# A change to a kernel

A Trainium2 kernel in raw Bass. Each change is traced through the code before it is run; then its result is given, and at the end why.

## The inputs

From the reference program:

~~~python
kernel_name = 'mk_prb_d1_jaxref_r4_c1c510'
~~~

The reference program's inputs, by name, type and shape:

~~~text
L0_attn_x: float32 [4, 512, 512]
L0_attn_ln1_g: float32 [512]
L0_attn_ln1_b: float32 [512]
L0_attn_ln2_g: float32 [512]
L0_attn_ln2_b: float32 [512]
L0_attn_tm_g: float32 [512]
L0_attn_tm_b: float32 [512]
L0_attn_time_decay: float32 [512]
L0_attn_time_first: float32 [512]
L0_attn_Wk: float32 [512, 512]
L0_attn_Wv: float32 [512, 512]
L0_attn_Wr: float32 [512, 512]
L0_attn_Wo: float32 [512, 512]
L0_attn_bo: float32 [512]
L0_attn_cm_g: float32 [512]
L0_attn_cm_b: float32 [512]
L0_attn_Wck: float32 [512, 2048]
L0_attn_Wcv: float32 [2048, 512]
L0_attn_Wcr: float32 [512, 512]
L0_ffn_Wq: float32 [512, 512]
L0_ffn_Wk: float32 [512, 512]
L0_ffn_Wv: float32 [512, 512]
L0_ffn_Wo: float32 [512, 512]
L0_ffn_w_ln1: float32 [512]
L0_ffn_w_ln2: float32 [512]
L0_ffn_Wr: float32 [8, 512]
L0_ffn_Wg: float32 [8, 1024, 512]
L0_ffn_Wu: float32 [8, 1024, 512]
L0_ffn_Wd: float32 [8, 512, 1024]
~~~

## The kernel

This version passes the check below. Parts that the changes do not touch are left out, as marked.

~~~python
from contextlib import ExitStack
import concourse.bass as bass
from concourse import mybir
F32 = mybir.dt.float32
F32R = mybir.dt.float32r
BF16 = mybir.dt.bfloat16
ALU = mybir.AluOpType
ACT = mybir.ActivationFunctionType
AX = mybir.AxisListType
P = 128
B, S, H = 4, 512, 512
TT = S // P
HC = H // P
# ... lines 14 to 37 left out
    return pe.matmul(out, lhsT=w_lo, rhs=x_hi, start=False, stop=last)
def time_mix_phase(nc, psum, ident, d):
    ZERO_PARTS = 32
    ZEROS = TILES * TILE * H // (B * ZERO_PARTS * P)
    assert ZEROS * B * ZERO_PARTS * P == TILES * TILE * H
    MOMENTS, AFFINE = 2 * TT + 2, 2 * TT
    STATS_A = 3 * MOMENTS + AFFINE
    STATS_C = 2 * MOMENTS + AFFINE
    with ExitStack() as ctx:
        def sb(name, shape, dt=F32):
            return ctx.enter_context(nc.sbuf_tensor("tm_" + name, shape, dt))
        def sem(name):
            return ctx.enter_context(nc.semaphore("tm_" + name))
        with ExitStack() as shared:
            w_stage = shared.enter_context(nc.sbuf_tensor("tm_w_stage", [P, 3, HC * H], F32))
        xn_res = sb("xn_res", [P, TT, H])
        t2 = sb("t2", [P, TT, H])
        xcT = sb("xcT", [P, HC, S])
        vmix_wide = xcT[:, 0, :].rearrange("p (m n) -> p m n", m=HC)
        w_hi = sb("w_hi", [P, 3, HC, H], F32R)
        w_lo = sb("w_lo", [P, 3, HC, H], F32R)
        wo = sb("wo", [P, HC, H])
        bo_row = sb("bo_row", [1, H])
        ones_row = sb("ones_row", [1, P])
        vecs = sb("vecs", [P, 8, HC])
        rows = sb("rows", [P, 4, H])
        one_minus_tf = sb("one_minus_tf", [P, HC])
        steps_left = sb("steps_left", [P, S])
        decay = sb("decay", [P, HC, S])
        x_in = sb("x_in", [P, TT, H])
        xn = sb("xn", [P, TT, H])
        t1 = sb("t1", [P, TT, H])
        xT = sb("xT", [P, HC, S + 2])
        x_hi = sb("x_hi", [P, HC, S], F32R)
        x_lo = sb("x_lo", [P, HC, S], F32R)
        mix = sb("mix", [P, HC, S])
        m_hi = sb("m_hi", [P, HC, S], F32R)
        m_lo = sb("m_lo", [P, HC, S], F32R)
        x2 = sb("x2", [P, TT, H])
        xc_hi = sb("xc_hi", [P, HC, S], F32R)
        xc_lo = sb("xc_lo", [P, HC, S], F32R)
        vmix = sb("vmix", [P, HC])
        A, C = 0, 1
        stats = sb("stats", [P, 2, TT, 6])
        mv = sb("mv", [P, 2, TT, 2])
        rstd = sb("rstd", [P, 2, TT])
        nmr = sb("nmr", [P, 2, TT])
        var_eps = sb("var_eps", [P, 2, TT])
        spare = sb("spare", [P, 8])
        minus_half = sb("minus_half", [P, TT])
        zeros = sb("zeros", [P, ZEROS])
        const_in = sem("const_in")
        w_in = sem("w_in")
        w_hi_ready = sem("w_hi_ready")
        w_lo_ready = sem("w_lo_ready")
        consts_ready = sem("consts_ready")
        steps_ready = sem("steps_ready")
        x_loaded = sem("x_loaded")
        stat = [sem("stat_a"), sem("stat_c")]
        rstd_ready = [sem("rstd_a_ready"), sem("rstd_c_ready")]
        xn_ready = sem("xn_ready")
        norm_ready = [sem("norm_a_ready"), sem("norm_c_ready")]
        x_turned = sem("x_turned")
        xc_turned = sem("xc_turned")
        x_split = sem("x_split")
        x_lo_ready = sem("x_lo_ready")
        mix_step = sem("mix_step")
        m_hi_ready = sem("m_hi_ready")
        m_lo_ready = sem("m_lo_ready")
        v_done = sem("v_done")
        vmix_step = sem("vmix_step")
        r_done = sem("r_done")
        r_ready = sem("r_ready")
        res_loaded = sem("res_loaded")
        x2_step = sem("x2_step")
        xc_hi_ready = sem("xc_hi_ready")
        xc_lo_ready = sem("xc_lo_ready")
        rc_done = sem("rc_done")
        rc_ready = sem("rc_ready")
        xn_out = sem("xn_out")
# ... lines 118 to 124 stand in the diff
        block = ctx.enter_context(nc.Block())
        @block.sync
        def _(sp):
            def load_x(b):
                sp.dma_start(x_in[:, :, :], d["x"][b].rearrange(tokens, p=P)).then_inc(x_loaded, 16)
            def xn_rows_out(b):
                sp.wait_ge(xn_ready, b * TT + TT)
                sp.dma_start(d["xn"][b].rearrange(tokens, p=P), xn[:, :, :]).then_inc(xn_out, 16)
            def xc_halves_out(b):
                sp.wait_ge(xc_hi_ready, b * HC + HC)
                sp.dma_start(d["xc_hi"][b], xc_hi[:, :, :].bitcast(F32)).then_inc(xc_out, 16)
                sp.wait_ge(xc_lo_ready, b * HC + HC)
                sp.dma_start(d["xc_lo"][b], xc_lo[:, :, :].bitcast(F32)).then_inc(xc_out, 16)
            def sequence(b, before, more, more2):
                sp.wait_ge(xn_out, b * 16 + 16)
                sp.dma_start(xn_res[:, :, :], d["xn"][b].rearrange(tokens, p=P)).then_inc(res_loaded, 16)
                if more:
                    xn_rows_out(b + 1)
                if more2:
                    load_x(b + 2)
                sp.dma_start(d["tiles_in"].rearrange("r h -> (r h)").rearrange(
                    "(b n p e) -> b p n e", b=B, n=ZERO_PARTS, p=P)[b],
                    zeros[:, :].unsqueeze(1).to_broadcast([P, ZERO_PARTS, ZEROS])).then_inc(w_in, 16)
                sp.wait_ge(x2_step, b * 2 * TT + 2 * TT)
                sp.dma_start(d["x2"][b].rearrange(tokens, p=P), x2[:, :, :]).then_inc(x2_out, 16)
                if before:
                    xc_halves_out(b - 1)
            load_x(0)
            sp.dma_start(vecs[:, :, :], d["vecs"]).then_inc(const_in, 16)
            for n in range(4):
                sp.dma_start(rows[:, n, :], d["rows"][n:n + 1, :].partition_broadcast(P)).then_inc(const_in, 16)
# ... lines 156 to 164 stand in the diff
            with sp.Fori(1, B - 2) as b:
                sequence(b, True, True, True)
            sequence(B - 2, True, True, False)
            sequence(B - 1, True, False, False)
            xc_halves_out(B - 1)
            sp.wait_ge(w_in, 16 * (3 + B))
            sp.wait_ge(xn_out, 16 * B)
            sp.wait_ge(x2_out, 16 * B)
            sp.wait_ge(xc_out, 32 * (B + 1))
            sp.wait_ge(rc_out, 16 * (B + 1))
        @block.gpsimd
        def _(pool):
            pool.iota(steps_left[:, :], [[-1, S]], base=S - 1, channel_multiplier=0,
                      allow_small_or_imprecise_dtypes=True).then_inc(steps_ready, 1)
            pool.memset(minus_half[:, :], -0.5).then_inc(steps_ready, 1)
            pool.wait_ge(steps_ready, 2)
            def inverse_root(chain, at):
                pool.wait_ge(stat[chain], at + 2 * TT + 1)
                pool.tensor_tensor(rstd[:, chain, :], var_eps[:, chain, :], minus_half[:, :],
                                   ALU.pow).then_inc(rstd_ready[chain], 1)
            def low(dst, src, hi, hi_ready, first, step, ready):
                for c in range(HC):
                    pool.wait_ge(hi_ready, first + step * (c + 1))
                    pool.tensor_tensor(dst[:, c, :], src(c), hi[:, c, :].bitcast(F32), ALU.subtract).then_inc(ready, 1)
            def low_x(b):
                low(x_lo, lambda c: xT[:, c, 1:S + 1], x_hi, x_split, b * 2 * HC, 2, x_lo_ready)
            def low_mix(b):
                low(m_lo, lambda c: mix[:, c, :], m_hi, m_hi_ready, b * HC, 1, m_lo_ready)
            def low_xc(b, xcT):
                low(xc_lo, lambda c: xcT[:, c, :], xc_hi, xc_hi_ready, b * HC, 1, xc_lo_ready)
            def sequence(b, before, more):
                if before:
                    inverse_root(C, (b - 1) * STATS_C)
                if more:
                    inverse_root(A, (b + 1) * STATS_A)
                if before:
                    inverse_root(C, (b - 1) * STATS_C + MOMENTS + AFFINE)
                if more:
                    inverse_root(A, (b + 1) * STATS_A + MOMENTS)
                    inverse_root(A, (b + 1) * STATS_A + 2 * MOMENTS + AFFINE)
                if before:
                    low_xc(b - 1, xcT)
                if more:
                    low_x(b + 1)
                    low_mix(b + 1)
            inverse_root(A, 0)
            inverse_root(A, MOMENTS)
            inverse_root(A, 2 * MOMENTS + AFFINE)
            low_x(0)
            low_mix(0)
            sequence(0, False, True)
            with pool.Fori(1, B - 1) as b:
                sequence(b, True, True)
            sequence(B - 1, True, False)
            inverse_root(C, (B - 1) * STATS_C)
            inverse_root(C, (B - 1) * STATS_C + MOMENTS + AFFINE)
            low_xc(B - 1, mix)
        @block.scalar
        def _(act):
            def normed(dst, src, chain, at, ready):
                act.wait_ge(stat[chain], at + MOMENTS)
                for j in range(TT):
                    act.activation(dst[:, j, :], src[:, j, :], ACT.Identity, bias=nmr[:, chain, j:j + 1],
                                   scale=rstd[:, chain, j:j + 1]).then_inc(ready, 1)
            def norm_x(b):
                normed(xn, x_in, A, b * STATS_A, xn_ready)
            def norm_x1(b):
                normed(t1, t1, A, b * STATS_A + 2 * MOMENTS + AFFINE, norm_ready[A])
            def norm_x2(b):
                normed(t2, t2, C, b * STATS_C + MOMENTS + AFFINE, norm_ready[C])
            def split_x(b):
                for c in range(HC):
                    act.wait_ge(x_turned, b * HC + c + 1)
                    act.activation(xT[:, c, 1:S + 1], psum[c][:, :], ACT.Identity, bias=vecs[:, V_TMB, c:c + 1],
                                   scale=vecs[:, V_TMG, c:c + 1]).then_inc(x_split, 1)
                    act.activation(x_hi[:, c, :], psum[c][:, :], ACT.Identity, bias=vecs[:, V_TMB, c:c + 1],
                                   scale=vecs[:, V_TMG, c:c + 1]).then_inc(x_split, 1)
            def split_xc(b, xcT):
                act.wait_ge(xc_out, b * 32 + 32)
                for c in range(HC):
                    act.wait_ge(xc_turned, b * HC + c + 1)
                    act.activation(xcT[:, c, :], psum[HC + c][:, :], ACT.Identity, bias=vecs[:, V_CMB, c:c + 1],
                                   scale=vecs[:, V_CMG, c:c + 1])
                    act.activation(xc_hi[:, c, :], psum[HC + c][:, :], ACT.Identity, bias=vecs[:, V_CMB, c:c + 1],
                                   scale=vecs[:, V_CMG, c:c + 1]).then_inc(xc_hi_ready, 1)
            def high_mix(b):
                for c in range(HC):
                    act.wait_ge(mix_step, b * 2 * HC + 2 * c + 2)
                    act.activation(m_hi[:, c, :], mix[:, c, :], ACT.Copy).then_inc(m_hi_ready, 1)
            def gate_r(b, before):
                if before:
                    act.wait_ge(x2_out, b * 16)
                for j in range(TT):
                    act.wait_ge(r_done, b * R + j + 1)
                    act.activation(x2[:, j, :], psum[HC + j][:, :], ACT.Sigmoid).then_inc(r_ready, 1)
            def gate_rc(b, rc):
                for j in range(TT):
                    act.wait_ge(rc_done, b * TT + j + 1)
                    act.activation(rc[:, j, :], psum[HC + j][:, :], ACT.Sigmoid).then_inc(rc_ready, 1)
                act.wait_ge(rc_ready, b * TT + 2 * TT)
                act.dma_start(d["rc"][b].rearrange(tokens, p=P), rc[:, :, :]).then_inc(rc_out, 16)
            def sequence(b, before, more):
                if more:
                    norm_x(b + 1)
                if before:
                    norm_x2(b - 1)
                gate_r(b, before)
                if more:
                    norm_x1(b + 1)
                if before:
                    split_xc(b - 1, xcT)
                if more:
                    split_x(b + 1)
                    high_mix(b + 1)
                if before:
                    gate_rc(b - 1, xcT)
            norm_x(0)
            act.wait_ge(const_in, 16 * N_CONST)
            act.wait_ge(steps_ready, 2)
            for c in range(HC):
                act.activation(decay[:, c, :], steps_left[:, :], ACT.Exp,
                               scale=vecs[:, V_TD, c:c + 1]).then_inc(w_hi_ready, 1)
            for n in range(3):
                act.wait_ge(w_in, 16 * (n + 1))
                act.activation(w_hi[:, n, :, :].rearrange("p k n -> p (k n)"), w_stage[:, n, :],
                               ACT.Copy).then_inc(w_hi_ready, 1)
            norm_x1(0)
            split_x(0)
            high_mix(0)
            sequence(0, False, True)
            with act.Fori(1, B - 1) as b:
                sequence(b, True, True)
            sequence(B - 1, True, False)
            norm_x2(B - 1)
            split_xc(B - 1, mix)
            gate_rc(B - 1, mix)
        @block.vector
        def _(dve):
            def moments(chain, src, at, eps):
                for j in range(TT):
                    dve.bn_stats(stats[:, chain, j, :], src[:, j, :]).then_inc(stat[chain], 1)
                dve.wait_ge(stat[chain], at + TT)
                dve.memset(spare[:, 4:5], 0.0)
                for j in range(TT):
                    dve.bn_aggr(mv[:, chain, j, :], stats[:, chain, j, :]).then_inc(stat[chain], 1)
                dve.wait_ge(stat[chain], at + 2 * TT)
                dve.tensor_scalar(var_eps[:, chain, :], mv[:, chain, :, 1], eps, None, ALU.add).then_inc(stat[chain], 1)
            def scales(chain, at, turn):
                dve.wait_ge(rstd_ready[chain], turn + 1)
                dve.scalar_tensor_tensor(nmr[:, chain, :], mv[:, chain, :, 0], -1.0, rstd[:, chain, :], ALU.mult,
                                         ALU.mult).then_inc(stat[chain], 1)
                dve.wait_ge(stat[chain], at + MOMENTS)
            def affine_norm(chain, dst, src, row_g, row_b, at):
                for j in range(TT):
                    dve.scalar_tensor_tensor(dst[:, j, :], src[:, j, :], mv[:, chain, j, 0:1], rows[:, row_g, :],
                                             ALU.subtract, ALU.mult).then_inc(stat[chain], 1)
                for j in range(TT):
                    dve.wait_ge(stat[chain], at + j + 1)
                    dve.scalar_tensor_tensor(dst[:, j, :], dst[:, j, :], rstd[:, chain, j:j + 1], rows[:, row_b, :],
                                             ALU.mult, ALU.add).then_inc(stat[chain], 1)
                dve.wait_ge(stat[chain], at + 2 * TT)
            def first_moments_x(b, before):
                dve.wait_ge(x_loaded, b * 16 + 16)
                if before:
                    dve.wait_ge(xn_out, b * 16)
                moments(A, x_in, b * STATS_A, LN_EPS)
            def norm_xn(b):
                at = b * STATS_A + MOMENTS
                dve.wait_ge(xn_ready, b * TT + TT)
                moments(A, xn, at, LN12_EPS)
                scales(A, at, b * 3 + 1)
                affine_norm(A, t1, xn, R_G1, R_B1, at + MOMENTS)
                moments(A, t1, at + MOMENTS + AFFINE, LN12_EPS)
                scales(A, at + MOMENTS + AFFINE, b * 3 + 2)
            def first_moments_x2(b):
                moments(C, x2, b * STATS_C, LN12_EPS)
            def norm_x2(b):
                at = b * STATS_C
                scales(C, at, b * 2)
                affine_norm(C, t2, x2, R_G2, R_B2, at + MOMENTS)
                moments(C, t2, at + MOMENTS + AFFINE, LN12_EPS)
            def mixed(b):
                for c in range(HC):
                    dve.wait_ge(x_split, b * 2 * HC + 2 * c + 2)
                    dve.tensor_scalar(mix[:, c, :], xT[:, c, 1:S + 1], vecs[:, V_TF, c:c + 1], None,
                                      ALU.mult).then_inc(mix_step, 1)
                    dve.wait_ge(mix_step, b * 2 * HC + 2 * c + 1)
                    dve.scalar_tensor_tensor(mix[:, c, :], xT[:, c, 0:S], one_minus_tf[:, c:c + 1], mix[:, c, :],
                                             ALU.mult, ALU.add).then_inc(mix_step, 1)
            def time_sums(b, before):
                for m in range(HC):
                    dve.wait_ge(v_done, b * HC + m + 1)
                    if m:
                        dve.wait_ge(vmix_step, b * (HC + 1) + m)
                    dve.tensor_tensor_reduce(steps_left[:, :], psum[m][:, :], decay[:, m, :], 1.0, 0.0, ALU.mult,
                                             ALU.add, vmix[:, m:m + 1]).then_inc(vmix_step, 1)
                dve.wait_ge(vmix_step, b * (HC + 1) + HC)
                if before:
                    dve.wait_ge(rc_out, b * 16)
                dve.tensor_copy(vmix_wide,
                                vmix[:, :].unsqueeze(2).to_broadcast([P, HC, P])).then_inc(vmix_step, 1)
            def residual(b):
                dve.wait_ge(r_done, b * R + R)
# ... lines 368 to 374 stand in the diff
                dve.wait_ge(x2_step, b * 2 * TT + 2 * TT)
            def sequence(b, before, more, more2):
                if more:
                    scales(A, (b + 1) * STATS_A, (b + 1) * 3)
                if before:
                    norm_x2(b - 1)
                time_sums(b, before)
                if before:
                    scales(C, (b - 1) * STATS_C + MOMENTS + AFFINE, (b - 1) * 2 + 1)
                if more:
                    norm_xn(b + 1)
                residual(b)
                first_moments_x2(b)
                if more2:
                    first_moments_x(b + 2, True)
                if more:
                    mixed(b + 1)
            dve.memset(ones_row[:, :], 1.0).then_inc(consts_ready, 1)
            for c in range(HC):
                dve.memset(xT[:, c, 0:1], 0.0).then_inc(consts_ready, 1)
            dve.memset(zeros[:, :], 0.0).then_inc(consts_ready, 1)
            for i, (sm, n) in enumerate(((xc_out, 32), (rc_out, 16), (rc_ready, TT))):
                dve.memset(spare[:, i:i + 1], 0.0).then_inc(sm, n)
            first_moments_x(0, False)
            scales(A, 0, 0)
            dve.wait_ge(const_in, 16 * N_CONST)
            dve.tensor_scalar(one_minus_tf[:, :], vecs[:, V_TF, :], -1.0, 1.0, ALU.mult,
# ... lines 402 to 413 stand in the diff
                sequence(b, True, True, True)
            sequence(B - 2, True, True, False)
            sequence(B - 1, True, False, False)
            dve.wait_ge(xc_turned, (B - 1) * HC)
            norm_x2(B - 1)
            scales(C, (B - 1) * STATS_C + MOMENTS + AFFINE, (B - 1) * 2 + 1)
        @block.tensor
        def _(pe):
            def turn(src, bank, done):
                for c in range(HC):
                    for j in range(TT):
                        t = pe.transpose(psum[bank + c][:, j * P:(j + 1) * P], src[:, j, c * P:(c + 1) * P], ident)
                    t.then_inc(done, 1)
            def turn_x(b):
                pe.wait_ge(norm_ready[A], b * TT + TT)
                turn(t1, 0, x_turned)
            def turn_xc(b):
                pe.wait_ge(norm_ready[C], b * TT + TT)
                turn(t2, HC, xc_turned)
            def by_token(n, hi, lo, done):
                for j in range(TT):
                    for k in range(HC):
                        cols = slice(j * P, (j + 1) * P)
                        last = mm3(pe, psum[HC + j][:, :], hi[:, k, cols], lo[:, k, cols],
                                   w_hi[:, n, k, :], w_lo[:, n, k, :], k == 0, k == HC - 1)
                    last.then_inc(done, 1)
            def v(b):
                for m in range(HC):
                    for k in range(HC):
                        if m == 0:
                            pe.wait_ge(x_lo_ready, b * HC + k + 1)
                        if m == 0 and k == 0:
                            pe.wait_ge(x_split, b * 2 * HC + 2 * HC)
                        cols = slice(m * P, (m + 1) * P)
                        last = mm3(pe, psum[m][:, :], w_hi[:, 0, k, cols], w_lo[:, 0, k, cols],
                                   x_hi[:, k, :], x_lo[:, k, :], k == 0, k == HC - 1)
                    last.then_inc(v_done, 1)
            def r(b):
                pe.wait_ge(m_lo_ready, b * HC + HC)
                by_token(1, m_hi, m_lo, r_done)
            def time_row(b):
                pe.wait_ge(vmix_step, b * (HC + 1) + HC + 1)
                for m in range(HC):
                    pe.matmul(psum[0][:, :], lhsT=vmix_wide[:, m, :], rhs=wo[:, m, :], start=(m == 0), stop=False)
                pe.matmul(psum[0][:, :], lhsT=ones_row[:, :], rhs=bo_row[:, :], start=False,
                          stop=True).then_inc(r_done, 1)
            def rc(b):
# ... lines 461 to 468 stand in the diff
                if before:
                    pe.wait_ge(r_ready, b * TT + TT)
                    turn_xc(b - 1)
                if more:
                    pe.wait_ge(x2_step, b * 2 * TT + TT)
                    turn_x(b + 1)
                if before:
# ... lines 476 to 483 stand in the diff
            sequence(B - 1, True, False)
            pe.wait_ge(rc_ready, B * TT)
            turn_xc(B - 1)
            rc(B - 1)
def channel_mix_phase(nc, psum, d, routing, acc, stage, first_tile):
    WD = HC * CH
    WW = WD + CK * H
    STEPS = 2 * B
    TURNS = CHUNKS_CM // 2
    tokens = "(j p) h -> p j h"
    with ExitStack() as ctx:
        def sb(nm, shape, dt=F32):
            return ctx.enter_context(nc.sbuf_tensor("cm_" + nm, shape, dt))
        def sem(nm):
            return ctx.enter_context(nc.semaphore("cm_" + nm))
        x_hi = sb("x_hi", [P, HC, B, S + 2], F32R)
        x_lo = sb("x_lo", [P, HC, B, S + 2], F32R)
        w_hi = sb("w_hi", [P, 2, WW], F32R)
        w_lo = sb("w_lo", [P, 2, WW], F32R)
        relu = sb("relu", [P, CK, S])
        a = sb("a", [P, CK, S])
        a_hi = sb("a_hi", [P, 2, CK, S], F32R)
        a_lo = sb("a_lo", [P, 2, CK, S], F32R)
        gates = [sb(f"gate{n}", [P, TT, H]) for n in range(3)]
        rows = gates[2]
        spare = sb("spare", [P, 8])
        x_loaded = [sem(f"x_loaded{b}") for b in range(B)]
        stage_in = [sem(f"stage_in{u}") for u in range(2)]
        w_hi_ready = [sem(f"w_hi_ready{u}") for u in range(2)]
        w_lo_ready = [sem(f"w_lo_ready{u}") for u in range(2)]
        zeroed = sem("zeroed")
        up_done = sem("up_done")
        relu_ready = sem("relu_ready")
        a_full = sem("a_full")
        a_hi_ready = sem("a_hi_ready")
        a_lo_ready = sem("a_lo_ready")
        y_done = sem("y_done")
        y_free = sem("y_free")
        gate_in = [sem(f"gate_in{n}") for n in range(3)]
        gated = sem("gated")
        pre_added = sem("pre_added")
        first_in = sem("first_in")
        rows_loaded = sem("rows_loaded")
        sent = sem("sent")
        up_bank = psum[0:CK]
        y_bank = psum[2 * CK:2 * CK + TT]
        route = Router(nc, ctx, psum[2], psum[3], routing)
        block = ctx.enter_context(nc.Block())
        @block.sync
        def _(sp):
            def load(u, n):
                sp.dma_start(stage[:, u, :], d["w_cm"][n]).then_inc(stage_in[u], 16)
            sp.dma_start(route.rows_in, d["route"].rearrange("b p t -> p b t")).then_inc(route.loaded, 16)
            load(0, 0)
            for b in range(B):
                sp.dma_start(x_hi[:, :, b, 2:S + 2].bitcast(F32), d["xc_hi"][b]).then_inc(x_loaded[b], 16)
                sp.dma_start(x_lo[:, :, b, 2:S + 2].bitcast(F32), d["xc_lo"][b]).then_inc(x_loaded[b], 16)
                if b == 0:
                    load(1, 1)
            with sp.Fori(0, TURNS - 1) as it:
                for u in range(2):
                    sp.wait_ge(w_lo_ready[u], it + 1)
                    load(u, it * 2 + u + 2)
            first_x, first_w, gain = first_tile
            sp.wait_ge(sent, B * 32 * TT)
            sp.wait_ge(route.step, route.DONE)
            sp.dma_start(gain[:, :, :], d["vecs"]).then_inc(first_in, 16)
            e = sp.value_load(routing[1][0:1, 0:1], min_val=0, max_val=E - 1)
            for n in range(2 * B):
                if n >= 3:
                    sp.wait_ge((gated, pre_added)[(n - 3) % 2], (n - 3) // 2 * TT + TT)
                sp.dma_start(gates[n % 3][:, :, :],
                             d[("rc", "pre")[n % 2]][n // 2].rearrange(tokens, p=P)).then_inc(gate_in[n % 3], 16)
                if n == 2:
                    for u in range(2):
                        sp.wait_ge(w_lo_ready[u], TURNS)
                    sp.dma_start(first_x[:, :, :],
                                 d["tiles_in"][0:TILE, :].rearrange("(j p) h -> p j h", p=P)).then_inc(first_in, 16)
                    sp.dma_start(first_w[:, :], d["w_moe"][e * CHUNKS_E]).then_inc(first_in, 16)
            sp.wait_ge(first_in, 16 * 3)
# ... lines 564 to 620 left out
        def _(dve):
# ... lines 622 to 627 left out
            def split(u, n):
                dve.wait_ge(w_hi_ready[u], n + 1)
                dve.tensor_tensor(w_lo[:, u, :], stage[:, u, :], w_hi[:, u, :].bitcast(F32),
                                  ALU.subtract).then_inc(w_lo_ready[u], 1)
# ... lines 632 to 669 left out
        def _(pe):
            def up(g, s, n):
                u, b = (s // B) % 2, s % B
                if b == 0:
                    pe.wait_ge(w_lo_ready[u], n + 1)
# ... lines 675 to 716 left out
        self.before = sb("before", [P, P], BF16)
# ... lines 718 to 1081 left out
def attention_phase(nc, psum, ident, ident_bf, causal, causal_t, d):
    N_W = 3
# ... lines 1084 to 1103 left out
    with ExitStack() as ctx:
# ... lines 1105 to 1124 left out
        wo, xp, base, xT = (x[:, :, :] for x in shared(
            ("wo", [P, HC, H], F32), ("xp", [P, TT, H], F32), ("base", [P, TT, H], F32), ("xT", [P, HC, S], F32)))
        junk1, rows, x = wo, wo, xT
# ... lines 1128 to 1155 left out
        const_in = sem("const_in")
        w_in = {n: sem(f"w_in{n}") for n in range(1, N_W)}
# ... lines 1158 to 1160 left out
        w_lo_ready = sem("w_lo_ready")
# ... lines 1162 to 1197 left out
        res_loaded = sem("res_loaded")
# ... lines 1199 to 1217 left out
        def _(sp):
# ... lines 1219 to 1237 left out
            def residual(b):
                sp.wait_ge(turned_scores_done, b * HEADS + SETS)
                sp.dma_start(wo, d["w_at"][N_W].rearrange("p (k n) -> p k n", k=HC)).then_inc(wo_in, 16)
                sp.dma_start(xp, d["xn"][b].rearrange(tokens, p=P)).then_inc(res_loaded, 16)
                sp.wait_ge(turned_scores_done, b * HEADS + HEADS)
                sp.dma_start(base, d["x2"][b].rearrange(tokens, p=P)).then_inc(res_loaded, 16)
                sp.dma_start(x, d["x"][b].rearrange(tokens, p=P)).then_inc(res_loaded, 16)
# ... lines 1245 to 1253 left out
            sp.dma_start(vecs[:, :, :], d["vecs"]).then_inc(const_in, 16)
            sp.dma_start(wr[:, :, :], d["w_r"]).then_inc(const_in, 16)
            sp.dma_start(w_stage[:, 0, :], d["w_at"][0]).then_inc(const_in, 16)
            for n in range(1, N_W):
                sp.dma_start(w_stage[:, n, :], d["w_at"][n]).then_inc(w_in[n], 16)
# ... lines 1259 to 1282 left out
        def _(pool):
# ... lines 1284 to 1299 left out
            def tail(b):
                pool.wait_ge(res_loaded, b * 48 + 48)
# ... lines 1302 to 1311 left out
        def _(act):
# ... lines 1313 to 1376 left out
            def high_wo(b):
                act.wait_ge(wo_in, b * 16 + 16)
                for k in range(HC):
                    act.activation(wo_hi[:, k, :], wo[:, k, :], ACT.Copy).then_inc(wo_hi_ready, 1)
# ... lines 1381 to 1397 left out
            def high_w(n):
                if n:
                    act.wait_ge(w_in[n], 16)
                act.activation(w_hi[:, n, :, :].rearrange("p k n -> p (k n)"), w_stage[:, n, :],
                               ACT.Copy).then_inc(w_hi_ready, 1)
            act.wait_ge(const_in, 48)
# ... lines 1404 to 1407 left out
            act.wait_ge(w_lo_ready, N_W)
# ... lines 1409 to 1428 left out
        def _(dve):
# ... lines 1430 to 1442 left out
            def low_wo(b):
                for k in range(HC):
                    dve.wait_ge(wo_hi_ready, b * HC + k + 1)
                    dve.tensor_tensor(wo_lo[:, k, :], wo[:, k, :], wo_hi[:, k, :].bitcast(F32),
# ... lines 1447 to 1495 left out
            def residual(b):
                dve.wait_ge(res_loaded, b * 48 + 48)
# ... lines 1498 to 1529 left out
            def low_w(n):
                dve.wait_ge(w_hi_ready, n + 1)
                dve.tensor_tensor(w_lo[:, n, :, :].rearrange("p k n -> p (k n)"), w_stage[:, n, :],
                                  w_hi[:, n, :, :].rearrange("p k n -> p (k n)").bitcast(F32),
                                  ALU.subtract).then_inc(w_lo_ready, 1)
            mean(0, 0)
            low_w(0)
            dve.wait_ge(const_in, 48)
            dve.wait_ge(x_turned, HC)
            low(x_lo, 0, x_hi, x_hi_ready, x_lo_ready, 0, V_W1)
            for n in range(1, N_W):
                low_w(n)
            dve.wait_ge(w_lo_ready, N_W)
# ... lines 1543 to 1561 left out
        def _(pe):
# ... lines 1563 to 1661 left out
            def v(b):
                pe.wait_ge(k_lo_ready, b * HC + HC)
                by_token(x_hi, x_lo, w_hi[:, 2, :, :], w_lo[:, 2, :, :], 0, v_done)
# ... lines 1665 to 1683 left out
            pe.wait_ge(const_in, 48)
            pe.wait_ge(w_lo_ready, 1)
            q(0)
            pe.wait_ge(w_lo_ready, N_W)
# ... lines 1688 to 1747 left out
def kernel(**inputs):
# ... lines 1749 to 1763 left out
    arrays = {
        "x": g["attn_x"],
        "w_tm": np.stack([in_tiles(g["attn_" + n]) for n in ("Wv", "Wr", "Wcr", "Wo")]),
# ... lines 1767 to 1783 left out
~~~

## The check

Each version is built for the chip and then run in the instruction-level simulator with its race detector on. The run must end, and the outputs must be finite and agree with the reference within bounds. A version can fail by a data race, a semaphore race, a deadlock, NaN or inf, wrong values, a read of memory that it has not written, or a refusal by the build. The simulator fills memory that was never written with NaN and refuses most reads of bytes that still belong to an earlier tile. The race detector takes semaphore waits and drains, with what follows from them, as order. Queue order serves between TensorE's matmuls and transposes, except in the row-tile case below; on another engine it does not order a compute instruction's write after an earlier compute instruction's read, whatever the distance. It also counts as data races, when nothing orders them, two engines on one PSUM bank and 32-partition quadrant, reads included; two matmuls from different row tiles of one tiling mode into one bank and quadrant; and two Pool instructions in which different Q7 cores both read or both write the same 16 partitions, the cores being counted from each operand's start partition. A wait on an engine's compute instruction covers its earlier compute instructions. Most reads of SBUF or PSUM bytes last written under another tensor's name are refused, padding included.

## Change 1, to the kernel above

~~~diff
--- before.py
+++ after.py
@@ -118,7 +118,7 @@
         x2_out = sem("x2_out")
         xc_out = sem("xc_out")
         rc_out = sem("rc_out")
-        N_CONST = 7
+        N_CONST = 6
         CONSTS = HC + 3
         R = TT + 1
         tokens = "(j p) h -> p j h"
@@ -156,9 +156,10 @@
             sp.dma_start(bo_row[:, :], d["rows"][4:5, :]).then_inc(const_in, 16)
             for n in range(3):
                 sp.dma_start(w_stage[:, n, :], d["w_tm"][n]).then_inc(w_in, 16)
-            sp.dma_start(wo[:, :, :], d["w_tm"][3].rearrange("p (k n) -> p k n", k=HC)).then_inc(const_in, 16)
+            sp.dma_start(wo[:, :, :], d["w_tm"][3].rearrange("p (k n) -> p k n", k=HC)).then_inc(res_loaded, 16)
             xn_rows_out(0)
             load_x(1)
+            sp.wait_ge(res_loaded, 16)
             sp.wait_ge(consts_ready, CONSTS)
             sp.wait_ge(w_lo_ready, 3)
             sequence(0, False, True, True)
@@ -368,7 +369,7 @@
                 for j in range(TT):
                     dve.wait_ge(r_ready, b * TT + j + 1)
                     dve.tensor_tensor(x2[:, j, :], x2[:, j, :], psum[0][:, :], ALU.mult).then_inc(x2_step, 1)
-                dve.wait_ge(res_loaded, b * 16 + 16)
+                dve.wait_ge(res_loaded, b * 16 + 32)
                 for j in range(TT):
                     dve.wait_ge(x2_step, b * 2 * TT + j + 1)
                     dve.tensor_tensor(x2[:, j, :], x2[:, j, :], xn_res[:, j, :], ALU.add).then_inc(x2_step, 1)
@@ -402,12 +403,15 @@
                               ALU.add).then_inc(consts_ready, 1)
             dve.wait_ge(consts_ready, CONSTS)
             norm_xn(0)
-            for n in range(3):
+            def low_w(n):
                 dve.wait_ge(w_hi_ready, HC + n + 1)
                 dve.tensor_tensor(w_lo[:, n, :, :].rearrange("p k n -> p (k n)"), w_stage[:, n, :],
                                   w_hi[:, n, :, :].rearrange("p k n -> p (k n)").bitcast(F32),
                                   ALU.subtract).then_inc(w_lo_ready, 1)
+            low_w(0)
+            low_w(1)
             mixed(0)
+            low_w(2)
             first_moments_x(1, True)
             sequence(0, False, True, True)
             with dve.Fori(1, B - 2) as b:
@@ -461,8 +465,8 @@
                 pe.wait_ge(xc_lo_ready, b * HC + HC)
                 by_token(2, xc_hi, xc_lo, rc_done)
             def sequence(b, before, more):
-                v(b)
                 if before:
+                    v(b)
                     pe.wait_ge(rc_ready, b * TT)
                 r(b)
                 time_row(b)
@@ -476,8 +480,11 @@
                     rc(b - 1)
             pe.wait_ge(consts_ready, CONSTS)
             turn_x(0)
+            pe.wait_ge(w_lo_ready, 1)
+            v(0)
             pe.wait_ge(w_lo_ready, 3)
             pe.wait_ge(const_in, 16 * N_CONST)
+            pe.wait_ge(res_loaded, 16)
             sequence(0, False, True)
             with pe.Fori(1, B - 1) as b:
                 sequence(b, True, True)
~~~

### Trace

1. The hunks, in order.
 - `N_CONST` goes from 7 to 6. It scales the `const_in` waits on ACT, DVE and PE.
 - SP: the `wo` load now increments `res_loaded` instead of `const_in`, and `sp.wait_ge(res_loaded, 16)` is added before `sequence(0, ...)`.
 - DVE `residual(b)`: the wait on `res_loaded` goes from `b * 16 + 16` to `b * 16 + 32`.
 - DVE start: the weight loop becomes `low_w(n)`, and `low_w(2)` moves behind `mixed(0)`. It touches `w_stage`, `w_hi`, `w_lo`, `mix`, `w_lo_ready`, `mix_step`.
 - PE `sequence`: `v(b)` runs only when `before` is true.
 - PE start: `w_lo_ready >= 1` then `v(0)` come before the wait for 3, and a wait `res_loaded >= 16` is added. It touches banks 0 to 3 and `v_done`.

2. Count of `const_in`. The loads left on it are `vecs` (16), four `rows` (64) and `bo_row` (16), which is 96 = 16 * 6. ACT, DVE and PE all wait for `16 * N_CONST` = 96, so each still sees the full sum. `wo` is no longer covered by that wait. Its only printed reader in this phase is `time_row`, on PE, through `rhs=wo[:, m, :]`. PE waits `res_loaded >= 16` before `sequence(0, ...)`, which holds the first `time_row`, so `wo` is landed there.

3. Count of `res_loaded`. `wo` gives 16. Then `sequence(b)` gives 16 for each `xn_res` load: 32 after b = 0, 48 after b = 1, 80 after b = 3. `residual(b)` waits for 32, 48, 64, 80, which matches at the first, middle and last trips.
 Can the `xn_res` load supply part of the first 16, so that PE goes on with half of `wo`? The Trainium skill warns that two DMAs in flight on one semaphore can fill each other's count. SP executes `sp.wait_ge(res_loaded, 16)` before it issues the first `xn_res` load, so the two are never in flight together. Between sequences SP waits `x2_step >= b * 2 * TT + 2 * TT`, whose last increments follow DVE's wait for the matching `res_loaded` value, so the next load also starts alone.
 PE may reach its wait when the count is already 32. The value only rises and is never cleared here, so a wait for at least 16 still means that `wo` has landed.

4. DVE order and deadlock. DVE now runs `norm_xn(0)`, `low_w(0)`, `low_w(1)`, `mixed(0)`, `low_w(2)`. `mixed(0)` waits for `x_split` 2, 4, 6, 8. These come from ACT `split_x(0)`, which follows the decay, the three `w_hi` copies and `norm_x1(0)`. `split_x(0)` waits for `x_turned` 1 to 4 from PE `turn_x(0)`, which needs `consts_ready` 7 and `norm_ready[A]` 4. The seven are `ones_row` 1, `xT` 4, `zeros` 1, `one_minus_tf` 1, all incremented before `norm_xn(0)`. `turn_x(0)` is ahead of every weight wait on PE, so nothing in this chain needs `low_w(2)`.
 PE's `v(0)` needs `x_lo_ready` 1 to 4 from Pool `low_x(0)` and `x_split` 8, both available without `low_w(2)`. PE's wait for 3 then follows DVE's `mixed(0)`, which does not depend on `v(0)`. SP's waits on `consts_ready` and `w_lo_ready >= 3` also close. No cycle appears.

5. Operands of the early `v(0)`. It reads `w_hi[:, 0, ...]`, `w_lo[:, 0, ...]`, `x_hi`, `x_lo`. `w_lo_ready` 1 comes only from `low_w(0)`, which waited `w_hi_ready >= HC + 1` = 5, that is four decay increments plus the first weight. So both halves of weight 0 are complete. DVE writes `w_lo` slices 1 and 2 while PE runs, which are different bytes. `r(0)` uses slice 1 only after `w_lo_ready >= 3`.
 Banks 0 to 3: `turn_x(0)` wrote them and ACT read them in `split_x(0)`. `v(0)` waits for `x_split` 8 before its first matmul, which is the last of those reads. DVE `time_sums(0)` reads bank m only after `v_done >= m + 1`, while PE is on other banks. `r(0)` writes banks 4 to 7, and `time_row(0)` writes bank 0 after `vmix_step >= 5`, when DVE has read all four.

6. `v` per batch. `sequence(0, False, True)` skips it and the prologue has done it. `Fori(1, B - 1)` covers b = 1 and 2 and `sequence(B - 1, True, False)` covers 3. `v_done` ends at 16, as DVE expects. On later trips `v(b)` still stands before the `rc_ready` wait.

7. Shared bytes. `w_stage` is 3 * 2048 * 4 = 24 KiB, released before `xn_res`, `t2` and `xcT` of 8 KiB each are taken. If the allocator reuses in order, `xcT` lies on `w_stage[:, 2, :]`, and `vmix_wide` is its first 2 KiB.
 Does the write of `vmix_wide` in `time_sums(0)` still follow the read by `low_w(2)`? Formerly `v_done` implied `w_lo_ready >= 3`; now it implies only 1. Both accesses are on DVE, where queue order does not order a write after a read. Before the `tensor_copy` stands `dve.wait_ge(vmix_step, b * (HC + 1) + HC)`, on a DVE reduce issued after `low_w(2)`. A wait on an engine's compute instruction covers its earlier compute instructions, so `low_w(2)` is finished. ACT's read of slice 2 was waited for by `low_w(2)` through `w_hi_ready >= 7`.
 The `xn_res` load stands behind SP's `w_lo_ready >= 3`. `t2` is first written in `norm_x2(0)`, in DVE's `sequence(1)`, far behind such waits. Each alias is written under its new name before being read.

8. Other orders that the old PE wait carried. `time_sums(0)` writes `steps_left`, read by ACT for `decay`. DVE itself waited `w_hi_ready >= 5` in `low_w(0)`, covering those four activations and the `decay` values. `first_moments_x(1, True)` still follows `mixed(0)`, whose `x_split` waits cover ACT's `norm_x1(0)` reads of `nmr` and `rstd`, so later rewrites of `nmr`, `rstd` and `var_eps` stay ordered. `split_x(1)` overwrites `x_hi` only after `x_turned` from `turn_x(1)`, which follows `v(0)` on PE; the Trainium skill states that matmuls start and complete in program order.

9. Legality. No operand, shape or tensor is new. `low_w` holds the same instruction as the loop, and no space changes.

10. Weighing. No count, order or alias was found broken. The riskiest new access is the `vmix_wide` write over `w_stage[:, 2, :]` once `v_done` no longer implies `low_w(2)`; the `vmix_step` wait closes it. The second is the shared `res_loaded`, closed by SP's added wait. The forecast is a pass.

Verdict before the run: it passes the check (chance of passing: 90 in 100).

### Result

The version failed with a semaphore race.

~~~text
SemaphoreRace: Activation (I-336) waits for semaphore $102 tm_w_in >= 16, which can be met by SP (I-92) (incremented it to 16) and also by SP (I-94) (incremented it to 48): on hardware the wait may pass after either.
~~~

## Trying a fix

The message says ACT's wait `w_in` >= 16 can be met by I-92, which raises it to 16, or I-94, which raises it to 48. SP issues three `w_stage` loads on `w_in` with no wait between them, so 16 does not identify slice 0. Formerly ACT first waited for `const_in` 112, including `wo`, issued behind those loads; its completions implied `w_in` 48. The change moved `wo` to `res_loaded` and set `N_CONST = 6`, so the 96 now ends before the weight loads. A repair must make ACT wait for all three: 16 * 3 = 48, before the first copy. Three semaphores would also do, but need changes to the zero loads' count too. The other printed partial counts, `res_loaded` included, have a wait between their loads.

~~~diff
--- before.py
+++ after.py
@@ -286,6 +286,6 @@
                 act.activation(decay[:, c, :], steps_left[:, :], ACT.Exp,
                                scale=vecs[:, V_TD, c:c + 1]).then_inc(w_hi_ready, 1)
+            act.wait_ge(w_in, 16 * 3)
             for n in range(3):
-                act.wait_ge(w_in, 16 * (n + 1))
                 act.activation(w_hi[:, n, :, :].rearrange("p k n -> p (k n)"), w_stage[:, n, :],
                                ACT.Copy).then_inc(w_hi_ready, 1)
~~~

At 48 every weight load has landed. The next `w_in` increment comes from a zero load behind SP's `w_lo_ready >= 3`, which follows the ACT copies and therefore this wait. SP loads the weights without waiting for ACT, so no cycle arises, and the early `v(0)` and separate `wo` count remain. The remaining risk is another order that `wo` on `const_in` carried; the printed `res_loaded` waits and `w_stage` reuses appear closed. Chance of passing: 88 in 100.

The patched version passed the check.

The run confirms that one ACT wait for all 48, ahead of the three copies, satisfies the check; the patched version was not run on a chip. The patch cures the fault: the first copy can no longer start on a partial sum. It gives up copying weight 0 while the loads of weights 1 and 2 are still under way. The early `v(0)` and the separate count for `wo` stay. The printed code shows no other place to mend.

## Why change 1 failed

For a wait for at least a count of DMA increments that is not already met by increments its engine knows to have landed, an increment that it did not count is safe only when ordered after the wait or after the increments that it counted; the later weight loads were ordered after neither. Before the change, ACT's earlier wait for the full `const_in` sum protected these lines: it included `wo`, issued by SP behind the weight loads, and the completions of `wo` implied `w_in` 48.

A chip could be harmed too (not run): the Trainium skill's DMA page says that two DMAs in flight on one semaphore can fill each other's count, so ACT may copy a `w_stage` slice not fully landed.

The trace in hindsight. Step 2 went wrong by what it left out. It said that each waiter on `const_in` "still sees the full sum" of 96 and that `wo` is "no longer covered by that wait", then followed only the readers of `wo`. It did not ask which earlier SP loads the old wait for 112 had also covered, although ACT's `const_in` wait stands before its `w_in` waits, with only the `steps_ready` wait and the decay activations between.

Step 3 named the very rule, two DMAs in flight on one semaphore, and applied it only to `res_loaded`. No step visited `act.wait_ge(w_in, 16 * (n + 1))`.

Step 5's "both halves of weight 0 are complete" is therefore unproved: `w_hi_ready` 5 shows that the copy ran, not that its source had landed. Step 8 looked for orders that the old PE wait carried, not for those that ACT's old `const_in` wait carried. Step 10's "No count, order or alias was found broken" reports only what was looked at: the riskiest place was ACT's `w_in` waits, not the `vmix_wide` write, and the forecast of a pass was wrong. The patched version passed with the `vmix_wide` write and the `res_loaded` counts unchanged.

To carry over. When a DMA is moved to another semaphore, list every earlier load on its queue that the old wait also covered. Then check that waits for partial sums of a semaphore shared by in-flight loads still have an order of their own.
